# A change to a kernel

A Trainium2 kernel in raw Bass. Each change is traced through the code before it is run; then its result is given, and at the end why.

## The inputs

From the reference program:

~~~python
kernel_name = 'mk_adj_resnorm_d2_adj_512_10e2f9'
_drawn_inputs = setup_inputs
def setup_inputs(seed: int = 0):
    np.random.seed(seed)
    _w = jnp.asarray
    def _rec_inputs():
        import jax
        import jax.numpy as jnp
        _gk = jax.random.key(seed)
        x = -0.0005207 + 1.001 * jax.random.normal(jax.random.fold_in(_gk, 1), (16, 1024, 512), jnp.float32)
        _w = (1.0 + jnp.arange(1024, dtype=jnp.float32)) ** -0.5
        _w = _w / _w.mean()
        _pij = jnp.clip(0.015625 * _w[:, None] * _w[None, :], 0.0, 1.0)
        _a = jax.random.uniform(jax.random.fold_in(_gk, 2), (16, 1024, 1024)) < _pij
        _a = jnp.logical_or(_a, jnp.eye(1024, dtype=bool))
        _af = _a.astype(jnp.float32)
        adj = _af
        return x, adj
    x, adj = _rec_inputs()
    def _L0_gnn_setup():
        import jax, jax.numpy as jnp
        import numpy as np
        N = 4096
        F_IN = 512
        UNITS = 64
        HEADS = 8
        NEG_BIG = -10000000000.0
        key = jax.random.key(seed)
        ks = jax.random.split(key, 7)
        X = jax.random.normal(ks[0], (1, N, F_IN), dtype=jnp.float32)
        A = (jax.random.uniform(ks[1], (1, N, N)) < 0.008).astype(jnp.float32)
        A = jnp.maximum(A, jnp.eye(N, dtype=jnp.float32)[None])
        glorot = lambda k, shp: jax.random.uniform(k, shp, jnp.float32, -1.0, 1.0) * jnp.sqrt(6.0 / (shp[-2] + shp[-1]))
        W = glorot(ks[2], (HEADS, F_IN, UNITS))
        b = jnp.zeros((HEADS, UNITS), dtype=jnp.float32)
        a_self = glorot(ks[3], (HEADS, UNITS, 1))[..., 0]
        a_neigh = glorot(ks[4], (HEADS, UNITS, 1))[..., 0]
        return {'X': X, 'A': A, 'W': W, 'b': b, 'a_self': a_self, 'a_neigh': a_neigh}
    _L0_gnn_all = _L0_gnn_setup()
    _L0_gnn_in = {k: v for k, v in _L0_gnn_all.items() if k in ('W', 'b', 'a_self', 'a_neigh', )}
    del _L0_gnn_all
    def _L1_gnn_setup():
        import jax, jax.numpy as jnp
        import numpy as np
        EPS = 1e-06
        key = jax.random.key(seed)
        k1, k2, k3 = jax.random.split(key, 3)
        B, N, F, O = (8, 4096, 512, 512)
        x = jax.random.normal(k1, (B, N, F), dtype=jnp.float32)
        adj = jax.random.uniform(k2, (B, N, N), dtype=jnp.float32)
        W = jax.random.normal(k3, (O, 2 * F), dtype=jnp.float32) * (1.0 / np.sqrt(2 * F))
        return {'x': x, 'adj': adj, 'W': W}
    _L1_gnn_all = _L1_gnn_setup()
    _L1_gnn_in = {k: v for k, v in _L1_gnn_all.items() if k in ('W', )}
    del _L1_gnn_all
    return {
        "x": x,
        "adj": adj,
        "L0_gnn_W": _L0_gnn_in["W"],
        "L0_gnn_b": _L0_gnn_in["b"],
        "L0_gnn_a_self": _L0_gnn_in["a_self"],
        "L0_gnn_a_neigh": _L0_gnn_in["a_neigh"],
        "L1_gnn_W": _L1_gnn_in["W"],
    }
def setup_inputs(seed=0):
    import zlib
    import numpy as np
    out = dict(_drawn_inputs(seed))
    spreads = {'L0_gnn_b': (0.0, 0.1)}
    factors = {}
    for name, (base, spread) in spreads.items():
        noise = np.random.default_rng([zlib.crc32(name.encode()), seed]).standard_normal(out[name].shape)
        drawn = base * np.exp(spread * noise) if base else spread * noise
        out[name] = jnp.asarray(drawn.astype(out[name].dtype))
    for name, factor in factors.items():
        out[name] = (out[name] * factor).astype(out[name].dtype)
    return out
~~~

## The kernel

This version passes the check below. Parts that the changes do not touch are left out, as marked.

~~~python
from contextlib import ExitStack
import concourse.bass as bass
from concourse import mybir
F32 = mybir.dt.float32
F32R = mybir.dt.float32r
BF16 = mybir.dt.bfloat16
F16 = mybir.dt.float16
ALU = mybir.AluOpType
ACT = mybir.ActivationFunctionType
AX = mybir.AxisListType
P = 128
LN_EPS = 1e-5
DEG_EPS = 1e-6
SLOPE = 0.2
STEP = 2.0 ** 100
X1_SCALE = 2.0 ** 11
MASK_SLOTS = 6
STEP_SLOTS = 3
PARTS = 3
class Signal:
    def __init__(self, sem, per_batch):
        self.sem, self.per_batch = sem, per_batch
    def wait(self, engine, batch, count):
        assert 0 < count <= self.per_batch
        engine.wait_ge(self.sem, batch * self.per_batch + count)
def gat_sage_kernel(nc, x, adj, gat_w, gat_b, gat_self, gat_neigh, sage_w, out):
    B, N, D = x.shape
    H, _, U = gat_w.shape
    T = N // P
    KC = D // P
    HALF = T // 2
    U1 = U + 1
    HU = H * U
    SC = 2 * H
    BANK = 512
# ... lines 36 to 47 stand in the diff
        def sem(name):
            return ctx.enter_context(nc.semaphore(name))
        ident = sb("ident", [P, P], F32)
# ... lines 51 to 54 left out
        bias_bc = sb("bias_bc", [P, HU], F32)
# ... lines 56 to 62 left out
        xs = sb("xs", [P, T, D], F32)
# ... lines 64 to 66 left out
        def head_buffer(k):
            return pool32[:, k * 2 * T * U1:(k + 1) * 2 * T * U1].rearrange("p (k t u) -> p k t u", k=2, t=T)
        val32 = head_buffer(0)
        weighted = head_buffer(1).rearrange("p k t u -> p (k t u)").rearrange("p (t k u) -> p t k u", k=2, u=U1)
        feat = sb("feat", [P, T, H, U1], F32)
        trh = sb("trh", [P, KC, HALF * P], F32R)
        trl = sb("trl", [P, KC, HALF * P], F32R)
# ... lines 74 to 83 left out
        val = sb("val", [P, 2, PARTS, 2, T, U1], BF16)
# ... lines 85 to 89 left out
        dn = sb("dn", [P, T, H], F32)
        ts = sb("ts", [P, T, H], F32)
        ts_lo = sb("ts_lo", [P, T, H], F32)
        ts_hi = sb("ts_hi", [P, T, H], F32)
        key_w = sb("key_w", [P, 2, T, H], F32)
        qry_w = sb("qry_w", [P, 2, T, H], F32)
        rden = sb("rden", [P, T, H], F32)
# ... lines 97 to 110 stand in the diff
        y_out = mask32[:, 2 * D:4 * D].rearrange("p (s d) -> p s d", s=2)
        w_raw = feat[:, 0:4, :, :].rearrange("p a b c -> p (a b c)")[:, 0:KC * HU].rearrange(
            "p (c n) -> p c n", c=KC)
# ... lines 114 to 116 left out
        sage_raw = xs[:, :, :].rearrange("p t d -> p (t d)").rearrange("p (c f) -> p c f", c=KC)
        pick32 = o2s[0:48, 0, 0:H]
        bank = [ctx.enter_context(nc.psum_tensor(f"bank{k}", [P, BANK], F32)) for k in range(6)]
        pair = ctx.enter_context(nc.psum_tensor("pair", [P, 2 * BANK], F32))
        bank += [pair[:, 0:BANK], pair[:, BANK:2 * BANK]]
        w_in = [sem(f"w_in{k}") for k in range(4)]
        pool_const, consts = sem("pool_const"), sem("consts")
# ... lines 124 to 128 left out
        def signal(name, per_batch):
            return Signal(sem(name), per_batch)
# ... lines 131 to 136 left out
        ft_ps = signal("ft_ps", T)
        ft_sb = signal("ft_sb", T)
# ... lines 139 to 147 left out
        weights = signal("weights", 4)
        chain = signal("chain", CHAIN)
        sb_ps = signal("sb_ps", H)
# ... lines 151 to 165 stand in the diff
        last_head_ok = signal("last_head_ok", 1)
# ... lines 167 to 178 stand in the diff
        agg_ps = signal("agg_ps", 2 * KC)
        aggt_hi = signal("aggt_hi", 2 * KC)
        aggt_lo = signal("aggt_lo", 2 * KC)
        x1t_ps = signal("x1t_ps", T)
        x1t_hi = signal("x1t_hi", T)
        x1t_lo = signal("x1t_lo", T)
        o1_ps = signal("o1_ps", T)
        o2_ps = signal("o2_ps", T)
# ... lines 187 to 200 stand in the diff
        block = ctx.enter_context(nc.Block())
        @block.sync
        def _(sp):
            for c in range(KC):
                sp.dma_start(w_raw[:, c, :].rearrange("p (h u) -> p h u", h=H),
                             gat_w[:, col(c), :].rearrange("h p u -> p h u")).then_inc(w_in[0], 16)
            sp.dma_start(a_bc[:, 0, :], rows(gat_self)).then_inc(w_in[1], 16)
            sp.dma_start(a_bc[:, 1, :], rows(gat_neigh)).then_inc(w_in[1], 16)
            sp.dma_start(bias_bc[:, :], rows(gat_b)).then_inc(w_in[2], 16)
            sp.dma_start(sage_raw, sage_w.rearrange("(c p) f -> p c f", p=P)).then_inc(w_in[3], 16)
            sp.sem_inc(y_stored[0], 16)
            sp.sem_inc(y_stored[1], 16)
            def load_x(b, t):
                sp.dma_start(xs[:, t, :], x[b, t * P:(t + 1) * P, :]).then_inc(x_in[t].sem, 16)
# ... lines 215 to 243 left out
        def _(pool):
# ... lines 245 to 247 left out
            pool.affine_select(out=ident[:], in_=ident[:], compare_op=ALU.not_equal, fill=1.0, base=0,
                               pattern=[[-1, P]], channel_multiplier=1).then_inc(consts, 1)
# ... lines 250 to 253 left out
                pool.wait_ge(pool_const, 3 if base == 0 else 4)
            pool.tensor_copy(pick[:], pick32).then_inc(consts, 1)
            pool.wait_ge(consts, 1)
# ... lines 257 to 269 stand in the diff
                pool.tensor_tensor(feat[:, :, h, :], weighted[:, :, 0, :], weighted[:, :, 1, :],
# ... lines 271 to 296 stand in the diff
                act.activation(o, i, ACT.Copy, scale=scale).then_inc(s, 1)
# ... lines 298 to 314 stand in the diff
                    if t == HALF:
                        sc_ps.wait(act, b, 1)
                    if t >= HALF:
                        ft_ps.wait(act, b, t - HALF + 1)
                    copy(trh[:, :, col(t % HALF)], bank[t % 2][:].rearrange("p (k n) -> p k n", k=KC), xt_hi.sem)
                def cast_adj(t):
                    act.wait_ge(a_in[t % 2], b * (16 * T // 2) + 16 * (t // 2) + 16)
# ... lines 322 to 330 stand in the diff
                    copy(sc_row[:, half], bank[6][0:SC, :], sc_f32.sem)
                    copy(sc_hl[0:SC, half], bank[6][0:SC, :], sc_hi.sem)
                def self_scores(h):
# ... lines 334 to 336 left out
                    copy(s_bc[:], pair[:], sb_sb.sem)
                    sb_sb.wait(act, b, h + 1)
                def make_step(g):
                    h, jt = divmod(g, T)
                    if g >= STEP_SLOTS:
# ... lines 342 to 372 stand in the diff
                    for jt in range(T):
                        g = h * T + jt
                        if g >= 3:
                            make_step(g)
                        if jt == 3 and h + 1 < H:
                            value_p0(b, h + 1)
# ... lines 379 to 384 stand in the diff
                    x1t_ps.wait(act, b, t + 1)
                    if t >= 1:
# ... lines 387 to 400 stand in the diff
                        copy(trh[:, f, :], bank[AGG_BANKS[half][f]][:], aggt_hi.sem)
                def by_degree(t):
                    if t == 0:
                        rdeg_ok.wait(act, b, 1)
                    o2_ps.wait(act, b, t + 1)
                    if t >= 2:
# ... lines 407 to 415 stand in the diff
                    by_degree(t)
                    if t == HALF - 1:
                        agg_high(1)
# ... lines 419 to 424 left out
        def _(dve):
            dve.wait_ge(w_in[0], 16 * KC)
            dve.tensor_copy(w0h[:], w_raw).then_inc(w_ready, 1)
            dve.wait_ge(w_ready, 1)
            dve.tensor_tensor(w0l[:], w_raw, w0h[:].bitcast(F32), ALU.subtract).then_inc(w_ready, 1)
            dve.wait_ge(w_in[1], 32)
            dve.wait_ge(consts, N_CONST)
            n = 0
            for c in range(KC):
                for k in range(2):
                    dve.tensor_tensor(prod[:, 0], w_raw[:, c, :], a_bc[:, k, :], ALU.mult).then_inc(wa_step, 1)
                    dve.wait_ge(wa_step, n + 1)
                    dve.tensor_reduce(wa32[:, c, k * H:(k + 1) * H], prod[:, 0].rearrange("p (h u) -> p h u", h=H),
                                      AX.X, ALU.add).then_inc(wa_step, 1)
# ... lines 439 to 442 left out
            dve.tensor_tensor(wal, wa32[:], wah.bitcast(F32),
                              ALU.subtract).then_inc(w_ready, 1)
            for c in range(2 * KC):
# ... lines 446 to 461 stand in the diff
                for k in range(GROUPS):
                    q0, q1 = k * QPB, min(T, (k + 1) * QPB)
                    sums_ps.wait(dve, b, h * GROUPS + k + 1)
                    dve.tensor_tensor(
                        weighted[:, q0:q1], bank[3 * (h % 2) + k][:, 0:(q1 - q0) * 2 * U1].rearrange(
# ... lines 467 to 472 stand in the diff
                    ins.then_inc(chain.sem, 1)
                    steps[0] += 1
                def linked():
                    chain.wait(dve, b, steps[0])
                link(dve.memset(feat[:, :, :, U:U1], 1.0))
                def x_low(t):
                    xt_hi.wait(dve, b, t + 1)
                    c = t % HALF
                    dve.tensor_tensor(trl[:, :, col(c)], bank[t % 2][:].rearrange("p (k n) -> p k n", k=KC),
                                      trh[:, :, col(c)].bitcast(F32), ALU.subtract).then_inc(xt_lo.sem, 1)
                def adj_rows(t):
                    at_ps.wait(dve, b, t + 1)
                    dve.tensor_copy(adj_t[:, :, col(t)],
                                    bank[2 + t % 2][:].bitcast(BF16).rearrange("p (k n) -> p k n", k=T)).then_inc(
                        at_sb.sem, 1)
                def score_low(i):
                    half = slice(i * HALF * P, (i + 1) * HALF * P)
# ... lines 490 to 513 stand in the diff
                n_of = nmax[:, H:SC].unsqueeze(1).broadcast_to([P, T, H])
                dve.tensor_tensor(dn[:], sc_nat[:, :, H:SC], n_of, ALU.subtract).then_inc(weights_in.sem, 1)
                link(dve.tensor_tensor(ts[:], sc_nat[:, :, 0:H], n_of, ALU.add))
                dve.tensor_scalar(n_step[:], sc_nat[:, :, H:SC], STEP, None, ALU.mult).then_inc(weights_in.sem, 1)
# ... lines 518 to 527 stand in the diff
                    if g >= MASK_SLOTS:
                        h0, j0 = divmod(g - MASK_SLOTS, T)
# ... lines 530 to 532 left out
                            mask_used.wait(dve, b, h0 * (T - 1) + j0 + 1)
                    dve.tensor_tensor(mask[:, 0, g % MASK_SLOTS], step[:, g % STEP_SLOTS], adj_t[:, jt, :],
# ... lines 535 to 588 stand in the diff
                    link(dve.bn_stats(stats[:, t % 2], xs[:, t, :]))
# ... lines 590 to 614 stand in the diff
                    s = t % 2
                    if t >= 2:
                        y_ok.wait(dve, b, t - 1)
                    o2_sb.wait(dve, b, t + 1)
                    dve.tensor_tensor(z[:, s], bank[O1_BANKS[s]][:], o2s[:, s], ALU.add).then_inc(o_sum.sem, 1)
                    o_sum.wait(dve, b, t + 1)
                    dve.scalar_tensor_tensor(out=z[:, s], in0=z[:, s], scalar=0.0, in1=xs[:, t, :],
                                             op0=ALU.max, op1=ALU.add).then_inc(res_ok.sem, 1)
                    res_ok.wait(dve, b, t + 1)
# ... lines 624 to 632 stand in the diff
                    link(dve.reciprocal(rs1[:, s:s + 1], sd1[:, s:s + 1]))
                    linked()
                    dve.wait_ge(y_stored[s], b * (16 * T // 2) + 16 * (t // 2) + 16)
                    dve.tensor_scalar(y_out[:, s], z[:, s], mv1[:, s, 0:1], rs1[:, s:s + 1],
                                      ALU.subtract, ALU.mult).then_inc(y_ok.sem, 1)
                def agg_low(half):
                    for f in range(KC):
                        aggt_hi.wait(dve, b, half * KC + f + 1)
                        dve.tensor_tensor(trl[:, f, :], bank[AGG_BANKS[half][f]][:], trh[:, f, :].bitcast(F32),
                                          ALU.subtract).then_inc(aggt_lo.sem, 1)
                agg_low(0)
                x1t_low(1)
                for t in range(T):
                    if t == HALF - 1:
# ... lines 647 to 655 left out
        def _(pe):
            def mm(o, l, r, start, stop):
                return pe.matmul(o, l, r, start=start, stop=stop, skip_group_check=True)
            pe.wait_ge(consts, 1)
            pe.wait_ge(w_in[3], 16)
            for f in range(2 * KC):
                if f >= 2:
                    pe.wait_ge(w1_lo, f - 1)
                for c in range(KC):
                    ins = pe.transpose(bank[f % 2][:, col(c)], sage_raw[:, c, f * P:(f + 1) * P], ident[:])
# ... lines 666 to 668 left out
            pe.wait_ge(consts, N_CONST)
            def split_product(o, lh, ll, rh, rl, first=True, last=True):
                n = len(lh)
                for k in range(n):
                    for i, (a, c) in enumerate(((lh[k], rh[k]), (lh[k], rl[k]), (ll[k], rh[k]))):
                        ins = mm(o, a, c, first and k == 0 and i == 0, last and k == n - 1 and i == 2)
                return ins
            with pe.Fori(0, B) as b:
                def features(t):
                    xt_lo.wait(pe, b, t + 1)
                    if t >= 2:
                        ft_sb.wait(pe, b, t - 1)
                    c = t % HALF
                    split_product(bank[4 + t % 2][:], [trh[:, k, col(c)] for k in range(KC)],
                                  [trl[:, k, col(c)] for k in range(KC)], [w0h[:, k, :] for k in range(KC)],
                                  [w0l[:, k, :] for k in range(KC)]).then_inc(ft_ps.sem, 1)
                def scores(i):
                    xt_lo.wait(pe, b, (i + 1) * HALF)
                    if i == 1:
                        sc_f32.wait(pe, b, 1)
                        sc_lo.wait(pe, b, 1)
                    split_product(bank[6][:], [wah_wide[:, k * SC:k * SC + P] for k in range(KC)],
                                  [wal_wide[:, k * SC:k * SC + P] for k in range(KC)],
                                  [trh[:, k, :] for k in range(KC)],
                                  [trl[:, k, :] for k in range(KC)]).then_inc(sc_ps.sem, 1)
                def turn_x(t):
                    x_in[t].wait(pe, b, 16)
                    if t >= 2:
                        xt_lo.wait(pe, b, t - 1)
                    for k in range(KC):
                        ins = pe.transpose(bank[t % 2][:, col(k)], xs[:, t, col(k)], ident[:])
                    ins.then_inc(xt_ps.sem, 1)
                def turn_adj(t):
                    adj_cast.wait(pe, b, t + 1)
                    if t >= 2:
                        at_sb.wait(pe, b, t - 1)
                    for jt in range(T):
# ... lines 706 to 735 stand in the diff
                        weights_in.wait(pe, b, 4)
                    else:
                        sb_sb.wait(pe, b, h)
                    for i in range(2):
# ... lines 740 to 758 stand in the diff
                            for kind in range(2):
                                at = (2 * i + kind) * U1
                                for part in range(PARTS):
                                    ins = mm(bank[3 * (h % 2) + k][:, at:at + U1],
                                             mask[:, kind, g % MASK_SLOTS, col(q)],
                                             val[:, h % 2, part, kind, jt, :],
# ... lines 765 to 772 left out
                    if h == H - 1:
                        sb_sb.wait(pe, b, H)
                        for q in range(T):
                            for jt in range(T):
                                ins = mm(bank[7][:, q:q + 1], adj_t[:, jt, col(q)], ones_bf[:], jt == 0, jt == T - 1)
                        ins.then_inc(deg_ps.sem, 1)
                def aggregate(half, f, jt):
                    for i, r in enumerate((x1h, x1l)):
                        ins = mm(bank[AGG_BANKS[half][f]][:], r[:, jt, col(f)],
                                 adj_t[:, jt, half * HALF * P:(half + 1) * HALF * P],
# ... lines 783 to 785 left out
                def turn_x1(t):
                    if t >= 1:
                        x1t_lo.wait(pe, b, t)
                    for k in range(KC):
                        ins = pe.transpose(bank[5][:, col(k)], xs[:, t, col(k)], ident[:])
                    ins.then_inc(x1t_ps.sem, 1)
                def own(t):
# ... lines 793 to 795 left out
                    split_product(bank[O1_BANKS[t % 2]][:], [x1t_h[:, k, :] for k in range(KC)],
                                  [x1t_l[:, k, :] for k in range(KC)], [w1h[:, k, :] for k in range(KC)],
                                  [w1l[:, k, :] for k in range(KC)]).then_inc(o1_ps.sem, 1)
                def neighbours(t):
                    aggt_lo.wait(pe, b, (t // HALF + 1) * KC)
                    if t >= 1:
                        o2_sb.wait(pe, b, t)
                    c = t % HALF
                    split_product(bank[2][:], [trh[:, k, col(c)] for k in range(KC)],
                                  [trl[:, k, col(c)] for k in range(KC)], [w1h[:, KC + k, :] for k in range(KC)],
                                  [w1l[:, KC + k, :] for k in range(KC)]).then_inc(o2_ps.sem, 1)
                for jt in range(T):
                    x1_lo.wait(pe, b, jt + 1)
                    for f in range(KC):
                        aggregate(0, f, jt)
                    for f in range(2):
                        aggregate(1, f, jt)
                    if jt == 1:
                        turn_x1(0)
                    if jt == 4:
# ... lines 816 to 844 left out
~~~

## The check

Each version is built for the chip and then run in the instruction-level simulator with its race detector on. The run must end, and the outputs must be finite and agree with the reference within bounds. A version can fail by a data race, a semaphore race, a deadlock, NaN or inf, wrong values, a read of memory that it has not written, or a refusal by the build. The simulator fills memory that was never written with NaN and refuses most reads of bytes that still belong to an earlier tile. The race detector takes semaphore waits and drains, with what follows from them, as order. Queue order serves between TensorE's matmuls and transposes, except in the row-tile case below; on another engine it does not order a compute instruction's write after an earlier compute instruction's read, whatever the distance. It also counts as data races, when nothing orders them, two engines on one PSUM bank and 32-partition quadrant, reads included; two matmuls from different row tiles of one tiling mode into one bank and quadrant; and two Pool instructions in which different Q7 cores both read or both write the same 16 partitions, the cores being counted from each operand's start partition. A wait on an engine's compute instruction covers its earlier compute instructions. Most reads of SBUF or PSUM bytes last written under another tensor's name are refused, padding included.

## Change 1, to the kernel above

~~~diff
--- before.py
+++ after.py
@@ -36,12 +36,17 @@
     TPB = BANK // P
     QPB = 3
     GROUPS = (T + QPB - 1) // QPB
-    POOL_KEYS = (1, 4, 6)
-    NPOOL = len(POOL_KEYS)
-    NDVE = T - NPOOL
+    lower_by, made = {}, [0, 0]
+    for h in range(H):
+        for jt in range(T):
+            by_pool = jt in (1, 4) or (jt == 6 and h < H - 1)
+            made[by_pool] += 1
+            lower_by[h, jt] = by_pool, made[by_pool]
+    NDVE, NPOOL = made
     AGG_BANKS = ((0, 1, 2, 6), (7, 3, 0, 1))
     O1_BANKS = (4, 6)
-    CHAIN = 5 + 5 * T
+    FIRST, SECOND = slice(0, HALF), slice(HALF, T)
+    CHAIN = 5 + 4 * T
     with ExitStack() as ctx:
         def sb(name, shape, dt):
             return ctx.enter_context(nc.sbuf_tensor(name, shape, dt))
@@ -97,14 +102,14 @@
         z = s_bc[:, :].rearrange("p (s d) -> p s d", s=2)
         stats = sb("stats", [P, 2, 6], F32)
         mv = sb("mv", [P, T, 2], F32)
-        ve = sb("ve", [P, T], F32)
         sd = sb("sd", [P, T], F32)
         rs = sb("rs", [P, T], F32)
         mv1 = sb("mv1", [P, 2, 2], F32)
-        ve1 = sb("ve1", [P, 2], F32)
         sd1 = sb("sd1", [P, 2], F32)
         rs1 = sb("rs1", [P, 2], F32)
         degc = sb("degc", [P, T], F32)
+        eps = sb("eps", [P, 2], F32)
+        nb = sb("nb", [P, T], F32)
         rdeg = sb("rdeg", [P, T], F32)
         mask32 = mask[:, :, :, :].rearrange("p k s n -> p (k s n)").bitcast(F32)
         o2s = mask32[:, 0:2 * D].rearrange("p (s d) -> p s d", s=2)
@@ -151,15 +156,15 @@
         sb_sb = signal("sb_sb", H)
         stepped = signal("stepped", H * T)
         mask1 = signal("mask1", H * T)
-        mask2_dve = signal("mask2_dve", H * NDVE)
-        mask2_pool = signal("mask2_pool", H * NPOOL)
+        mask2_dve = signal("mask2_dve", NDVE)
+        mask2_pool = signal("mask2_pool", NPOOL)
         mask_used = signal("mask_used", H * (T - 1))
         val_f32 = signal("val_f32", 2 * H)
-        val_p0 = signal("val_p0", H)
-        val_rest0 = signal("val_rest0", 1)
+        val_p0 = signal("val_p0", H + 1)
+        val_rest0 = signal("val_rest0", 2)
         val_rest = signal("val_rest", H - 1)
-        val_p1 = signal("val_p1", H)
-        val_p2 = signal("val_p2", H)
+        val_p1 = signal("val_p1", H + 1)
+        val_p2 = signal("val_p2", H + 1)
         sums_ps = signal("sums_ps", H * GROUPS)
         weighted_ok = signal("weighted_ok", H * GROUPS)
         head_ok = signal("head_ok", H - 1)
@@ -167,12 +172,12 @@
         deg_ps = signal("deg_ps", 1)
         deg_max = signal("deg_max", 1)
         rdeg_ok = signal("rdeg_ok", 1)
-        ln0_att = signal("ln0_att", T)
-        ln0_bias = signal("ln0_bias", T)
+        rden_ok = signal("rden_ok", 1)
+        ln0_norm = signal("ln0_norm", T)
         ln0_sum = signal("ln0_sum", T)
         ln0_mv = signal("ln0_mv", T)
-        ln0_ve = signal("ln0_ve", T)
         ln0_sd = signal("ln0_sd", T)
+        ln0_nb = signal("ln0_nb", T)
         x1_ok = signal("x1_ok", T)
         x1_hi = signal("x1_hi", T)
         x1_lo = signal("x1_lo", T)
@@ -187,14 +192,14 @@
         o2_sb = signal("o2_sb", T)
         o_sum = signal("o_sum", T)
         res_ok = signal("res_ok", T)
-        ln1_ve = signal("ln1_ve", T)
+        ln1_mv = signal("ln1_mv", T)
         ln1_sd = signal("ln1_sd", T)
         y_ok = signal("y_ok", T)
         def rows(v):
             return v.rearrange("h u -> (h u)").partition_broadcast(P)
         def col(c):
             return slice(c * P, (c + 1) * P)
-        N_CONST = 8
+        N_CONST = 10
         turnstile = sem("turnstile")
         def stand(engine):
             engine.sem_inc(turnstile, 1)
@@ -257,13 +262,14 @@
             pool.tensor_copy(ident_bf[:], ident[:]).then_inc(consts, 1)
             pool.memset(ones16[:], 1.0).then_inc(consts, 1)
             pool.memset(ones_bf[:], 1.0).then_inc(consts, 1)
+            pool.memset(eps[:, 0:1], LN_EPS / X1_SCALE ** 2).then_inc(consts, 1)
+            pool.memset(eps[:, 1:2], LN_EPS * X1_SCALE ** 2).then_inc(consts, 1)
             pool.memset(sc_hl[:].bitcast(F32), 0.0).then_inc(consts, 1)
             pool.memset(wah_wide[:].bitcast(F32), 0.0).then_inc(consts, 1)
             pool.memset(wal_wide[:].bitcast(F32), 0.0).then_inc(consts, 1)
-            pool.wait_ge(w_in[2], 16)
             def value_rest(b, h):
                 val_f32.wait(pool, b, 2 * h + 2)
-                val_p0.wait(pool, b, h + 1)
+                val_p0.wait(pool, b, h + 2)
                 pool.tensor_tensor(val32, val32, val[:, h % 2, 0], ALU.subtract).then_inc(val_rest.sem, 1)
             def add_branches(b, h):
                 weighted_ok.wait(pool, b, (h + 1) * GROUPS)
@@ -271,26 +277,37 @@
                                    ALU.add).then_inc(head_ok.sem, 1)
             with pool.Fori(0, B) as b:
                 for h in range(H):
-                    for i, jt in enumerate(POOL_KEYS):
+                    for jt in range(T):
+                        by_pool, _ = lower_by[h, jt]
+                        if not by_pool:
+                            continue
                         g = h * T + jt
                         mask1.wait(pool, b, g + 1)
                         pool.tensor_tensor(mask[:, 1, g % MASK_SLOTS], adj_t[:, jt, :],
                                            mask[:, 0, g % MASK_SLOTS],
                                            ALU.subtract).then_inc(mask2_pool.sem, 1)
-                        if i == 0 and h + 1 < H:
+                        if jt == 1 and h + 1 < H:
                             value_rest(b, h + 1)
-                        if i == 1 and h >= 1:
+                        if jt == 4 and h >= 1:
                             add_branches(b, h - 1)
+                def norm(t):
+                    if t >= 2:
+                        ln0_sum.wait(pool, b, t - 1)
+                    pool.tensor_tensor(z[:, t % 2].rearrange("p (h u) -> p h u", h=H), feat[:, t, :, 0:U],
+                                       rden[:, t, :].unsqueeze(2).broadcast_to([P, H, U]),
+                                       ALU.mult).then_inc(ln0_norm.sem, 1)
                 def x1_low(t):
                     x1_hi.wait(pool, b, t + 1)
                     pool.tensor_tensor(x1l[:, t, :], xs[:, t, :], x1h[:, t, :], ALU.subtract).then_inc(x1_lo.sem, 1)
+                rden_ok.wait(pool, b, 1)
+                last_head_ok.wait(pool, b, 1)
+                ln0_norm.wait(pool, b, 1)
+                norm(1)
+                norm(2)
                 for t in range(T):
-                    ln0_att.wait(pool, b, t + 1)
-                    pool.tensor_tensor(z[:, t % 2], z[:, t % 2], bias_bc[:], ALU.add).then_inc(ln0_bias.sem, 1)
-                    if t >= 2:
-                        x1_low(t - 2)
-                x1_low(T - 2)
-                x1_low(T - 1)
+                    x1_low(t)
+                    if t + 3 < T:
+                        norm(t + 3)
         @block.scalar
         def _(act):
             def copy(o, i, s, scale=1.0):
@@ -298,17 +315,17 @@
             for c in range(2 * KC):
                 act.wait_ge(w1_ps, c + 1)
                 copy(w1h[:, c, :], bank[c % 2][:], w1_hi)
-            def value_p0(b, h):
-                val_f32.wait(act, b, 2 * h + 2)
+            def value_p0(b, h, tiles=slice(0, T)):
+                val_f32.wait(act, b, 2 * h + (1 if tiles.stop == HALF else 2))
                 if h >= 2:
                     sums_ps.wait(act, b, (h - 1) * GROUPS)
-                copy(val[:, h % 2, 0], val32, val_p0.sem)
-            def value_p1(b, h):
+                copy(val[:, h % 2, 0, :, tiles], val32[:, :, tiles], val_p0.sem)
+            def value_p1(b, h, tiles=slice(0, T)):
                 if h == 0:
-                    val_rest0.wait(act, b, 1)
+                    val_rest0.wait(act, b, 1 if tiles.stop == HALF else 2)
                 else:
                     val_rest.wait(act, b, h)
-                copy(val[:, h % 2, 1], val32, val_p1.sem)
+                copy(val[:, h % 2, 1, :, tiles], val32[:, :, tiles], val_p1.sem)
             with act.Fori(0, B) as b:
                 def x_high(t):
                     xt_ps.wait(act, b, t + 1)
@@ -322,9 +339,6 @@
                     if t >= 2:
                         at_ps.wait(act, b, t - 1)
                     copy(adj_bf[:, t % 2], adj_nat[:, t % 2], adj_cast.sem)
-                def feature_rows(t):
-                    ft_ps.wait(act, b, t + 1)
-                    copy(feat[:, t, :, 0:U], bank[4 + t % 2][:].rearrange("p (h u) -> p h u", h=H), ft_sb.sem)
                 def score_rows(i):
                     sc_ps.wait(act, b, i + 1)
                     half = slice(i * HALF * P, (i + 1) * HALF * P)
@@ -342,31 +356,39 @@
                         mask1.wait(act, b, g - STEP_SLOTS + 1)
                     act.activation(step[:, g % STEP_SLOTS], s_bc[:], ACT.Relu, scale=STEP,
                                    bias=n_step[:, jt, h:h + 1]).then_inc(stepped.sem, 1)
-                for t in range(T):
-                    x_high(t)
-                    if t < 6:
-                        cast_adj(t)
-                    if 1 <= t <= HALF:
-                        feature_rows(t - 1)
-                    if t == HALF - 1:
-                        score_rows(0)
-                score_rows(1)
-                feature_rows(HALF)
-                cast_adj(6)
-                feature_rows(HALF + 1)
-                cast_adj(7)
-                for o, a, k in ((key_w[:, 0], dn, 1.0), (key_w[:, 1], dn, SLOPE),
-                                (qry_w[:, 0], ts_lo, 1.0 - SLOPE), (qry_w[:, 1], ts_hi, SLOPE - 1.0)):
+                def weight_exp(o, a, k):
                     weights_in.wait(act, b, 4)
                     act.activation(o, a[:], ACT.Exp, scale=k).then_inc(weights.sem, 1)
+                cast_adj(0)
+                cast_adj(1)
+                x_high(0)
+                cast_adj(2)
+                x_high(1)
+                x_high(2)
+                cast_adj(3)
+                x_high(3)
+                cast_adj(4)
+                x_high(4)
+                x_high(5)
+                score_rows(0)
+                x_high(6)
+                x_high(7)
+                cast_adj(5)
+                score_rows(1)
+                cast_adj(6)
+                cast_adj(7)
+                weight_exp(key_w[:, 0], dn, 1.0)
+                weight_exp(key_w[:, 1], dn, SLOPE)
+                value_p0(b, 0, FIRST)
+                weight_exp(qry_w[:, 0], ts_lo, 1.0 - SLOPE)
+                weight_exp(qry_w[:, 1], ts_hi, SLOPE - 1.0)
                 self_scores(0)
+                value_p1(b, 0, FIRST)
                 make_step(0)
-                feature_rows(HALF + 2)
                 make_step(1)
-                feature_rows(HALF + 3)
+                value_p0(b, 0, SECOND)
                 make_step(2)
-                value_p0(b, 0)
-                value_p1(b, 0)
+                value_p1(b, 0, SECOND)
                 for h in range(H):
                     if h >= 1:
                         self_scores(h)
@@ -379,6 +401,9 @@
                         if jt == 5 and h + 1 < H:
                             value_p1(b, h + 1)
                 def x1_high(t):
+                    ln0_nb.wait(act, b, t + 1)
+                    act.activation(xs[:, t, :], xs[:, t, :], ACT.Identity, bias=nb[:, t:t + 1],
+                                   scale=rs[:, t:t + 1]).then_inc(x1_ok.sem, 1)
                     x1_ok.wait(act, b, t + 1)
                     copy(x1h[:, t, :], xs[:, t, :], x1_hi.sem)
                 def x1t_high(t):
@@ -387,14 +412,12 @@
                         o1_ps.wait(act, b, t)
                     copy(x1t_h[:], bank[5][:].rearrange("p (k n) -> p k n", k=KC), x1t_hi.sem)
                 for t in range(T):
-                    ln0_ve.wait(act, b, t + 1)
-                    act.activation(sd[:, t:t + 1], ve[:, t:t + 1], ACT.Sqrt,
+                    ln0_mv.wait(act, b, t + 1)
+                    act.activation(sd[:, t:t + 1], mv[:, t, 1:2], ACT.Sqrt, bias=eps[:, 0:1],
                                    scale=1.0 / X1_SCALE ** 2).then_inc(ln0_sd.sem, 1)
-                    if t >= 1:
-                        x1_high(t - 1)
+                    x1_high(t)
                     if t == 3:
                         x1t_high(0)
-                x1_high(T - 1)
                 def agg_high(half):
                     for f in range(KC):
                         agg_ps.wait(act, b, half * KC + f + 1)
@@ -407,9 +430,9 @@
                         o_sum.wait(act, b, t - 1)
                     copy(o2s[:, t % 2], bank[2][:], o2_sb.sem, rdeg[:, t:t + 1])
                 def ln1_root(t):
-                    ln1_ve.wait(act, b, t + 1)
-                    act.activation(sd1[:, t % 2:t % 2 + 1], ve1[:, t % 2:t % 2 + 1],
-                                   ACT.Sqrt).then_inc(ln1_sd.sem, 1)
+                    ln1_mv.wait(act, b, t + 1)
+                    act.activation(sd1[:, t % 2:t % 2 + 1], mv1[:, t % 2, 1:2], ACT.Sqrt,
+                                   bias=eps[:, 1:2]).then_inc(ln1_sd.sem, 1)
                 agg_high(0)
                 x1t_high(1)
                 for t in range(T):
@@ -446,16 +469,24 @@
                 dve.wait_ge(w1_hi, c + 1)
                 dve.tensor_tensor(w1l[:, c, :], bank[c % 2][:], w1h[:, c, :].bitcast(F32),
                                   ALU.subtract).then_inc(w1_lo, 1)
-            def value_f32(b, h):
+            def value_f32(b, h, tiles):
                 if h >= 1:
-                    val_p2.wait(dve, b, h)
-                for k in range(2):
-                    dve.tensor_tensor(val32[:, k], feat[:, :, h, :],
-                                      key_w[:, k, :, h:h + 1].to_broadcast([P, T, U1]),
-                                      ALU.mult).then_inc(val_f32.sem, 1)
-            def value_p2(b, h):
-                val_p1.wait(dve, b, h + 1)
-                dve.tensor_tensor(val[:, h % 2, 2], val32, val[:, h % 2, 1], ALU.subtract).then_inc(val_p2.sem, 1)
+                    val_p2.wait(dve, b, h + 1)
+                dve.tensor_tensor(val32[:, :, tiles], feat[:, tiles, h, :].unsqueeze(1).broadcast_to([P, 2, HALF, U1]),
+                                  key_w[:, :, tiles, h:h + 1].to_broadcast([P, 2, HALF, U1]),
+                                  ALU.mult).then_inc(val_f32.sem, 1)
+            def value_rest0(b, tiles):
+                count = 1 if tiles.stop == HALF else 2
+                val_p0.wait(dve, b, count)
+                val_f32.wait(dve, b, count)
+                dve.tensor_tensor(val32[:, :, tiles], val32[:, :, tiles], val[:, 0, 0, :, tiles],
+                                  ALU.subtract).then_inc(val_rest0.sem, 1)
+            def value_p2(b, h, tiles=slice(0, T)):
+                if h == 0:
+                    val_rest0.wait(dve, b, 1 if tiles.stop == HALF else 2)
+                val_p1.wait(dve, b, 1 if tiles.stop == HALF else h + 2)
+                dve.tensor_tensor(val[:, h % 2, 2, :, tiles], val32[:, :, tiles], val[:, h % 2, 1, :, tiles],
+                                  ALU.subtract).then_inc(val_p2.sem, 1)
             def weigh_sums(b, h):
                 if h >= 1:
                     head_ok.wait(dve, b, h)
@@ -467,6 +498,7 @@
                             "p (q k u) -> p q k u", k=2, u=U1),
                         qry_w[:, :, q0:q1, h:h + 1].rearrange("p k q o -> p q k o").to_broadcast(
                             [P, q1 - q0, 2, U1]), ALU.mult).then_inc(weighted_ok.sem, 1)
+            dve.wait_ge(w_in[2], 16)
             with dve.Fori(0, B) as b:
                 steps = [0]
                 def link(ins):
@@ -490,24 +522,42 @@
                     sc_hi.wait(dve, b, i + 1)
                     dve.tensor_tensor(sc_hl[32:32 + SC, half], bank[6][0:SC, :],
                                       sc_hl[0:SC, half].bitcast(F32), ALU.subtract).then_inc(sc_lo.sem, 1)
-                for t in range(T):
-                    x_low(t)
-                    if t <= HALF:
-                        adj_rows(t)
-                    if t == HALF - 1:
-                        score_low(0)
-                score_low(1)
+                def feature_rows(t):
+                    ft_ps.wait(dve, b, t + 1)
+                    dve.tensor_tensor(feat[:, t, :, 0:U], bank[4 + t % 2][:].rearrange("p (h u) -> p h u", h=H),
+                                      bias_bc[:].rearrange("p (h u) -> p h u", h=H), ALU.add).then_inc(ft_sb.sem, 1)
+                adj_rows(0)
+                x_low(0)
+                adj_rows(1)
+                x_low(1)
+                x_low(2)
+                adj_rows(2)
+                feature_rows(0)
+                x_low(3)
+                adj_rows(3)
+                feature_rows(1)
+                adj_rows(4)
+                feature_rows(2)
+                x_low(4)
+                x_low(5)
+                score_low(0)
+                feature_rows(3)
+                x_low(6)
+                x_low(7)
+                feature_rows(4)
                 sc_f32.wait(dve, b, 2)
                 link(dve.tensor_reduce(nmax16[:], sc_row[:], AX.X, ALU.max))
+                score_low(1)
                 linked()
                 dve.tensor_scalar(diag16[:], ident[0:SC, 0:SC], nmax16[:, 0:1], None,
                                   ALU.mult).then_inc(diag_ok.sem, 1)
-                adj_rows(HALF + 1)
                 nat_ps.wait(dve, b, 1)
                 dve.tensor_copy(sc_nat[:], bank[7][:, 0:T * SC].rearrange("p (t s) -> p t s", t=T)).then_inc(
                     nat_sb.sem, 1)
+                feature_rows(5)
+                adj_rows(5)
+                adj_rows(6)
                 nat_sb.wait(dve, b, 1)
-                adj_rows(HALF + 2)
                 max_ps.wait(dve, b, 1)
                 link(dve.tensor_copy(nmax[:], bank[6][:, 0:SC]))
                 linked()
@@ -518,10 +568,15 @@
                 linked()
                 dve.tensor_scalar(ts_lo[:], ts[:], 0.0, None, ALU.min).then_inc(weights_in.sem, 1)
                 dve.tensor_scalar(ts_hi[:], ts[:], 0.0, None, ALU.max).then_inc(weights_in.sem, 1)
-                adj_rows(T - 1)
+                adj_rows(7)
                 for s in range(2):
                     dve.wait_ge(y_stored[s], b * (16 * T // 2) + 16)
                 at_sb.wait(dve, b, T)
+                ft_sb.wait(dve, b, HALF)
+                weights.wait(dve, b, 2)
+                value_f32(b, 0, FIRST)
+                feature_rows(6)
+                value_rest0(b, FIRST)
                 def mask_upper(g):
                     h, jt = divmod(g, T)
                     stepped.wait(dve, b, g + 1)
@@ -535,54 +590,49 @@
                                       ALU.min).then_inc(mask1.sem, 1)
                 def mask_lower(g):
                     h, jt = divmod(g, T)
-                    if jt not in POOL_KEYS:
+                    if not lower_by[h, jt][0]:
                         mask1.wait(dve, b, g + 1)
                         dve.tensor_tensor(mask[:, 1, g % MASK_SLOTS], adj_t[:, jt, :], mask[:, 0, g % MASK_SLOTS],
                                           ALU.subtract).then_inc(mask2_dve.sem, 1)
                 mask_upper(0)
+                value_p2(b, 0, FIRST)
+                mask_lower(0)
+                feature_rows(7)
                 mask_upper(1)
-                mask_lower(0)
                 ft_sb.wait(dve, b, T)
-                weights.wait(dve, b, 4)
-                value_f32(b, 0)
+                value_f32(b, 0, SECOND)
                 mask_upper(2)
-                val_p0.wait(dve, b, 1)
-                val_f32.wait(dve, b, 2)
-                dve.tensor_tensor(val32, val32, val[:, 0, 0], ALU.subtract).then_inc(val_rest0.sem, 1)
+                value_rest0(b, SECOND)
                 mask_lower(2)
-                val_rest0.wait(dve, b, 1)
-                value_p2(b, 0)
+                value_p2(b, 0, SECOND)
                 for g in range(3, H * T):
                     h, jt = divmod(g, T)
                     mask_upper(g)
                     if g >= 4:
                         mask_lower(g - 1)
                     if jt == (0 if h else 3) and h + 1 < H:
-                        value_f32(b, h + 1)
+                        value_f32(b, h + 1, FIRST)
+                        value_f32(b, h + 1, SECOND)
                     if jt == 2 and h >= 1:
                         weigh_sums(b, h - 1)
                     if jt == 6 and h + 1 < H:
                         value_p2(b, h + 1)
                 mask_lower(H * T - 1)
-                deg_ps.wait(dve, b, 1)
-                dve.tensor_scalar(degc[:], bank[7][:, 0:T], DEG_EPS, None, ALU.max).then_inc(deg_max.sem, 1)
-                deg_max.wait(dve, b, 1)
-                dve.reciprocal(rdeg[:], degc[:]).then_inc(rdeg_ok.sem, 1)
+                head_ok.wait(dve, b, H - 1)
+                link(dve.reciprocal(rden[:, :, 0:H - 1].unsqueeze(3), feat[:, :, 0:H - 1, U:U1]))
                 weigh_sums(b, H - 1)
                 weighted_ok.wait(dve, b, H * GROUPS)
                 dve.tensor_tensor(feat[:, :, H - 1, :], weighted[:, :, 0, :], weighted[:, :, 1, :],
                                   ALU.add).then_inc(last_head_ok.sem, 1)
                 last_head_ok.wait(dve, b, 1)
-                link(dve.reciprocal(rden[:].unsqueeze(3), feat[:, :, :, U:U1]))
+                dve.reciprocal(rden[:, :, H - 1:H].unsqueeze(3), feat[:, :, H - 1:H, U:U1]).then_inc(rden_ok.sem, 1)
                 linked()
-                def ln0_norm(t):
-                    if t >= 2:
-                        ln0_sum.wait(dve, b, t - 1)
-                    dve.tensor_tensor(z[:, t % 2].rearrange("p (h u) -> p h u", h=H), feat[:, t, :, 0:U],
-                                      rden[:, t, :].unsqueeze(2).broadcast_to([P, H, U]),
-                                      ALU.mult).then_inc(ln0_att.sem, 1)
+                rden_ok.wait(dve, b, 1)
+                dve.tensor_tensor(z[:, 0].rearrange("p (h u) -> p h u", h=H), feat[:, 0, :, 0:U],
+                                  rden[:, 0, :].unsqueeze(2).broadcast_to([P, H, U]),
+                                  ALU.mult).then_inc(ln0_norm.sem, 1)
                 def ln0_stats(t):
-                    ln0_bias.wait(dve, b, t + 1)
+                    ln0_norm.wait(dve, b, t + 1)
                     dve.scalar_tensor_tensor(out=xs[:, t, :], in0=z[:, t % 2], scalar=0.0, in1=xs[:, t, :],
                                              op0=ALU.max, op1=ALU.add).then_inc(ln0_sum.sem, 1)
                     ln0_sum.wait(dve, b, t + 1)
@@ -590,25 +640,24 @@
                     linked()
                     stand(dve)
                     dve.bn_aggr(mv[:, t, :], stats[:, t % 2]).then_inc(ln0_mv.sem, 1)
-                    ln0_mv.wait(dve, b, t + 1)
-                    dve.tensor_scalar(ve[:, t:t + 1], mv[:, t, 1:2], LN_EPS, None, ALU.add).then_inc(ln0_ve.sem, 1)
-                def ln0_end(t):
+                def ln0_factors(t):
                     ln0_sd.wait(dve, b, t + 1)
                     link(dve.reciprocal(rs[:, t:t + 1], sd[:, t:t + 1]))
                     linked()
-                    dve.tensor_scalar(xs[:, t, :], xs[:, t, :], mv[:, t, 0:1], rs[:, t:t + 1],
-                                      ALU.subtract, ALU.mult).then_inc(x1_ok.sem, 1)
+                    dve.scalar_tensor_tensor(out=nb[:, t:t + 1], in0=mv[:, t, 0:1], scalar=-1.0, in1=rs[:, t:t + 1],
+                                             op0=ALU.mult, op1=ALU.mult).then_inc(ln0_nb.sem, 1)
                 def x1t_low(t):
                     x1t_hi.wait(dve, b, t + 1)
                     dve.tensor_tensor(x1t_l[:], bank[5][:].rearrange("p (k n) -> p k n", k=KC),
                                       x1t_h[:].bitcast(F32), ALU.subtract).then_inc(x1t_lo.sem, 1)
-                ln0_norm(0)
-                ln0_norm(1)
                 for t in range(T):
                     ln0_stats(t)
-                    if t + 2 < T:
-                        ln0_norm(t + 2)
-                    ln0_end(t)
+                    ln0_factors(t)
+                    if t == 0:
+                        deg_ps.wait(dve, b, 1)
+                        dve.tensor_scalar(degc[:], bank[7][:, 0:T], DEG_EPS, None, ALU.max).then_inc(deg_max.sem, 1)
+                        deg_max.wait(dve, b, 1)
+                        dve.reciprocal(rdeg[:], degc[:]).then_inc(rdeg_ok.sem, 1)
                     if t == 4:
                         x1t_low(0)
                 def ln1(t):
@@ -624,9 +673,7 @@
                     link(dve.bn_stats(stats[:, s], z[:, s]))
                     linked()
                     stand(dve)
-                    link(dve.bn_aggr(mv1[:, s], stats[:, s]))
-                    linked()
-                    dve.tensor_scalar(ve1[:, s:s + 1], mv1[:, s, 1:2], LN_EPS * X1_SCALE ** 2, None, ALU.add).then_inc(ln1_ve.sem, 1)
+                    dve.bn_aggr(mv1[:, s], stats[:, s]).then_inc(ln1_mv.sem, 1)
                 def ln1_end(t):
                     s = t % 2
                     ln1_sd.wait(dve, b, t + 1)
@@ -706,30 +753,39 @@
                         ins = pe.transpose(bank[2 + t % 2][:].bitcast(BF16)[:, col(jt)], adj_bf[:, t % 2, col(jt)],
                                            ident_bf[:])
                     ins.then_inc(at_ps.sem, 1)
-                for t in range(T):
-                    turn_x(t)
-                    if t <= HALF:
-                        turn_adj(t)
-                    if 1 <= t < HALF:
-                        features(t - 1)
-                    if t == HALF - 1:
-                        scores(0)
-                    if t == HALF:
-                        features(HALF - 1)
+                turn_adj(0)
+                turn_x(0)
+                turn_adj(1)
+                turn_x(1)
+                turn_x(2)
+                turn_adj(2)
+                features(0)
+                turn_x(3)
+                turn_adj(3)
+                features(1)
+                turn_x(4)
+                turn_adj(4)
+                features(2)
+                turn_x(5)
+                scores(0)
+                features(3)
+                turn_x(6)
+                turn_x(7)
+                features(4)
                 scores(1)
-                features(HALF)
-                turn_adj(HALF + 1)
+                features(5)
                 sc_f32.wait(pe, b, 2)
                 stand(pe)
                 for t in range(T):
                     ins = pe.transpose(bank[7][:, t * SC:(t + 1) * SC], sc_row[:, col(t)], ident[0:SC, 0:SC])
                 ins.then_inc(nat_ps.sem, 1)
-                features(HALF + 1)
-                turn_adj(HALF + 2)
+                turn_adj(5)
+                turn_adj(6)
                 diag_ok.wait(pe, b, 1)
                 sc_lo.wait(pe, b, 2)
                 mm(bank[6][:, 0:SC], ones16[:], diag16[:], True, True).then_inc(max_ps.sem, 1)
-                turn_adj(HALF + 3)
+                turn_adj(7)
+                features(6)
                 def broadcast(h):
                     if h == 0:
                         nat_sb.wait(pe, b, 1)
@@ -740,19 +796,18 @@
                         ins = mm(bank[6 + i], pick[:, h:h + 1].to_broadcast([48, P]),
                                  sc_hl[:, i * BANK:(i + 1) * BANK], True, True)
                     ins.then_inc(sb_ps.sem, 1)
-                features(HALF + 2)
                 broadcast(0)
-                features(HALF + 3)
+                features(7)
                 for h in range(H):
-                    val_p2.wait(pe, b, h + 1)
+                    val_p2.wait(pe, b, h + 2 if h else 1)
                     if h >= 2:
                         weighted_ok.wait(pe, b, (h - 1) * GROUPS)
                     for jt in range(T):
                         g = h * T + jt
-                        if jt in POOL_KEYS:
-                            mask2_pool.wait(pe, b, h * NPOOL + POOL_KEYS.index(jt) + 1)
-                        else:
-                            mask2_dve.wait(pe, b, h * NDVE + jt - sum(k < jt for k in POOL_KEYS) + 1)
+                        if h == 0 and jt == HALF:
+                            val_p2.wait(pe, b, 2)
+                        by_pool, count = lower_by[h, jt]
+                        (mask2_pool if by_pool else mask2_dve).wait(pe, b, count)
                         mask1.wait(pe, b, g + 1)
                         for q in range(T):
                             k, i = divmod(q, QPB)
~~~

### Trace

1. Hunks in order.
- Constants: `lower_by` replaces `POOL_KEYS`; `CHAIN = 5 + 4 * T`; slices FIRST and SECOND.
- Buffers: `ve`, `ve1` leave; `eps` [P,2] and `nb` [P,T] arrive.
- Signals: `mask2_*` become totals, `val_p0`, `val_rest0`, `val_p1` and `val_p2` grow, `rden_ok`, `ln0_norm`, `ln0_nb`, `ln1_mv` are new; `N_CONST` is 10.
- Pool: eps memsets, `norm(t)`, the bias add gone.
- ACT: split value copies, a hand-written prologue, Identity writing `xs`, Sqrt with bias.
- DVE: `feature_rows` adds bias from banks 4/5; value work is split in halves; the degree read of bank 7 moves into the LN0 loop.
- PE: prologue reordered; mask and value counts changed.

2. Space: `ve` and `ve1` were 32 + 8 bytes, `nb` and `eps` are 32 + 8. No growth.

3. Counts. Chain links: memset, nmax16, nmax, ts, first reciprocal = 5; LN0 has bn_stats and reciprocal, LN1 the same, so 4T. This agrees with 37. Constants: ident, pick, ident_bf, ones16, ones_bf, two eps, three zero memsets = 10. Lower masks: Pool makes 3*7 + 2 = 23, DVE 41. g=62 (h=7, jt=6) goes to DVE on both sides, and each maker follows the enumeration order.

4. Value counts. Head 0 gives two increments of `val_p0`, `val_p1`, `val_p2`; head h ends at h+2, total 9 = H+1. `value_f32(b, 1)` waits `val_p2` 2, `value_p2(b, 1)` waits `val_p1` 3, PE waits `val_p2` 3. For h=0, PE waits 1, then 2 at jt=4, matching tiles 0-3 and 4-7. `val_f32` gives two per head, so 2h+2 holds.

5. Can the new prologue deadlock? ACT: cast 0,1, x 0, cast 2, x 1,2, cast 3, x 3, cast 4, x 4,5. PE `turn_x(2)` needs `xt_lo` 1, which DVE gives second. `turn_adj(4)` needs cast 5 and `at_sb` 3, both already reachable. `x_high(4)` needs `sc_ps` 1; PE reaches `scores(0)` after `turn_x(5)`, which needs `xt_lo` 4, the `x_low(3)` before it. `turn_x(6)` needs `xt_lo` 5: `x_low(4)` follows `feature_rows(2)`, whose product precedes `scores(0)`. `scores(1)` needs `xt_lo` 8 and `sc_lo` 1, both earlier on DVE. `turn_adj(7)` needs `at_sb` 6, given by `adj_rows(5)` before the `max_ps` wait. The order runs through.

6. Head 0 start: `value_f32` FIRST, ACT p0 FIRST, rest0, ACT p1 FIRST, `make_step(0)`, `mask_upper(0)`, `value_p2` FIRST. Then `feature_rows(7)` needs `features(7)`, which needs `ft_sb` 6 from `feature_rows(5)`. `value_f32` SECOND follows `mask_upper(1)`, as ACT expects between `make_step(1)` and `make_step(2)`. No cycle.

7. Does dropping `weights.wait(dve, b, 4)` leave `qry_w` open? ACT issues both query exps before `make_step(0)`, and `stepped.wait(dve, b, g + 1)` covers ACT's earlier instructions. Ordered.

8. Is PE safe in issuing `turn_adj(0)` first, on bank 2? Its reader in the batch before is ACT's `by_degree(7)`; `adj_cast.wait(pe, b, 1)` is a later ACT instruction. Bank 3 was read by `agg_high(1)` and `agg_low(1)`; `aggt_lo` 8 was waited by PE in `neighbours`. Both ordered.

9. Bias folding: `feat` becomes xW + b, the denominator column stays 1, and scores use `wa`, without bias. Weighted sum over denominator gives the old result plus b. For LN0, sqrt(var/S² + eps/S²) is the former root, and x*rs + nb with nb = -mean*rs is the former normalisation. LN1 likewise. Values hold.

10. `ln0_norm` is incremented by DVE once, then by Pool, which first does `ln0_norm.wait(pool, b, 1)`. `norm(2)` waits `ln0_sum` 1 before rewriting `z[:, 0]`. `rden` heads 0-6 precede the `rden_ok` instruction on DVE. `s_bc` readers are covered because DVE waited for every step. `nb` and `rs` reach ACT through `ln0_nb`, and `mv` returns to DVE through `ln0_sd`. Closed.

11. The degree read moved. Formerly, `dve.tensor_scalar(degc[:], bank[7][:, 0:T], ...)` and its `deg_max` wait stood ahead of all LN0 work. Now, at t=0, DVE issues `ln0_stats(0)`, `ln0_factors(0)`, which increments `ln0_nb`, and only then waits `deg_ps` and reads bank 7. Who writes bank 7 next? `AGG_BANKS[1][0]` is 7, and PE at jt=0 runs `aggregate(1, 0, 0)` after aggregates 0-3 of half 0.

12. What does PE wait for there? Only `x1_lo.wait(pe, b, 1)`. Back along the chain: `x1_low(0)` on Pool waits `x1_hi` 1; ACT's `x1_high(0)` waits `ln0_nb` 1; that increment belongs to the `nb` instruction, before the degree read. A wait covers earlier instructions of DVE, not the later `degc`. Pool's `norm(1)` and `norm(2)` need only `rden_ok` 1, `last_head_ok` 1, `ln0_norm` 1 and `ln0_sum` 1. `deg_ps` orders PE's degree matmuls before the read, not the reverse. `rdeg_ok` is waited by ACT in `by_degree(0)`, after `agg_high(0)`, far too late. The unseen tail of `aggregate` follows its first `mm` call, so it cannot guard the first write.

13. Thus PE's write of bank 7, partitions 0-127, and DVE's read of columns 0-7 are unordered. The Trainium skill (PSUM page) says a TensorE write beside a VectorE read in one bank and quadrant collides, and asks for a semaphore guard by bank. The aggregate would also overwrite the degrees themselves. In time, DVE probably reads first, but the detector takes order from semaphores only. At t=0 the next DVE waits come after the read and bind nothing on PE.

14. Remaining LN1 places: `mv1[:, s]` is rewritten for t+2 only after `y_ok.wait(dve, b, t - 1)`, behind `ln1_end`; `sd1` follows `ln1_mv`. Those close.

15. No earlier deadlock, bad count or illegal operand was found. The forecast is a data race on bank 7 in batch 0: the `degc` read against `aggregate(1, 0, 0)`, present on every schedule as a missing order.

Verdict before the run: it fails with a data race (chance of passing: 5 in 100).

### Result

The version failed with a data race.

~~~text
PsumBankConflict: PSUM bank conflict (core 0): PE WRITE(pair) and the earlier DVE READ(pair) both use PSUM bank 7, partitions 0-31, and nothing orders them: the earlier instruction is DVE instruction #230 and engine PE is only synchronized with DVE instructions through #229.
Prior Instruction I-2072 : DVE TensorScalarPtr wait:S[deg_ps]>=R[DVE_tmp_1300] out=[dt.float32@degc_set:[[8, 128], [1, 8]]] in=[dt.float32@pair_set+512:[[1024, 128], [1, 8]], 0.000001] op0=AluOpType.max reverse0=False op1=AluOpType.bypass reverse1=False apply_transpose=False is_tensor_scalar_addr=False is_scalar_tensor_tensor=False is_tensor_tensor_scan=False negate_second_output=False  update:S[deg_max]++1
Current Instruction I-6333 :  PE Matmult out=[dt.float32@pair_set+512:[[1024, 128], [1, 512]]] in=[dt.bfloat16@adj_t_set+512:[[8192, 128], [1, 512]], dt.float16@x1_parts_set:[[8192, 128], [1, 128]]] start_tensor_calc=True stop_tensor_calc=False tile_size=(128, 128) tile_position=(0, 0) 
~~~

## Trying a fix

Steps 11 to 13 found this fault. Prior instruction I-2072, DVE #230 waiting on `deg_ps`, is the `degc` read of bank 7; I-6333 is `aggregate(1, 0, 0)`. PE is synchronized only through #229, the `nb` instruction that increments `ln0_nb`. PE needs a wait on `deg_max`.

~~~diff
--- before.py
+++ after.py
@@ -864,4 +864,6 @@
                     for f in range(KC):
                         aggregate(0, f, jt)
+                    if jt == 0:
+                        deg_max.wait(pe, b, 1)
                     for f in range(2):
                         aggregate(1, f, jt)
~~~

`deg_max` is incremented by the bank 7 read itself, so the first aggregate there follows it in every batch, and the degree read keeps its new place. No count or space changes. DVE reaches the read without any later PE result, so no cycle arises; the next batch's increment follows PE's own `deg_ps`. The remaining risk is a second fault later in LN0, LN1 or batch 1 that the early stop hid. Chance of passing: 87 in 100.

The patched version passed the check.

The run confirms that the added wait closes the reported pair and that no later fault shows in the check; the patched version was not run on a chip. The patch cures the fault: PE waits on the read's own increment. The degree read keeps its new place, and the aggregates into banks 0, 1, 2 and 6 may still overlap it. What it gives up is any start of `aggregate(1, 0, 0)` before that read ends.

## Why change 1 failed

Before the change, the bank 7 read stood ahead of all LN0 work on DVE, so the increment of `x1_ok`, which led through ACT and Pool to `x1_lo`, covered it.

The deciding rule is in the check: two engines on one PSUM bank and quadrant need an order. The PSUM page of the Trainium skill makes an actual overlap a collision error. Four aggregates and the ACT and Pool work lie between, so whether a chip would overlap is not settled.

The trace in hindsight. The forecast was right, by the real cause. Steps 11 and 12 decided it, and step 13 named the rule.

Step 12 reasons wrongly in "so it cannot guard the first write": four calls `aggregate(0, f, 0)` run the unprinted tail before `aggregate(1, 0, 0)`. That point rested on left-out lines; the message settles that nothing there orders the pair. Step 13 is too narrow in "the detector takes order from semaphores only": by the check, drains and the queue order between TensorE instructions count too, but neither orders this pair.

The recounts hold: 23 and 41 lower masks, 37 chain links, 10 constants, 9 value increments. The patched version, which adds only one PE wait, also bears out the closed doubts about deadlock and counts in steps 3 to 6.

To carry over. When a PSUM read is moved later on its engine, find the next access by another engine, write or read, to that bank and quadrant and check that its wait descends from an increment on the moved read or on a later compute instruction or drain of the read's engine, not from an instruction the read now follows.
